# A change to a kernel

A Trainium2 kernel in Tile. Each change is traced through the code before it is run; then its result is given, and at the end why.

## The inputs

From the reference program:

~~~python
kernel_name = 'mk_xattn_ffn_d2_seqx_r4_4ac187'
~~~

The reference program's inputs, by name, type and shape:

~~~text
x: float32 [4, 1024, 256]
ctx_1024: float32 [4, 64, 256]
L0_xattn_conv_w: float32 [4, 256, 256]
L0_xattn_conv_b: float32 [256]
L0_ffn_routing_W: float32 [8, 256]
L0_ffn_expert_bias: float32 [8]
L0_ffn_sW1: float32 [256, 128]
L0_ffn_sb1: float32 [128]
L0_ffn_sW2: float32 [128, 256]
L0_ffn_sb2: float32 [256]
L0_ffn_rW1: float32 [8, 256, 128]
L0_ffn_rb1: float32 [8, 128]
L0_ffn_rW2: float32 [8, 128, 256]
L0_ffn_rb2: float32 [8, 256]
L1_xattn_Wq: float32 [256, 1024]
L1_xattn_bq: float32 [1024]
L1_xattn_Wk: float32 [256, 1024]
L1_xattn_bk: float32 [1024]
L1_xattn_Wv: float32 [256, 1024]
L1_xattn_bv: float32 [1024]
L1_xattn_Wo: float32 [1024, 256]
L1_xattn_bo: float32 [256]
L1_ffn_Wr: float32 [256, 8]
L1_ffn_W1: float32 [8, 256, 384]
L1_ffn_W2: float32 [8, 384, 256]
L1_ffn_W3: float32 [8, 256, 384]
~~~

## The kernel

This version passes the check below. Parts that the changes do not touch are left out, as marked.

~~~python
import math
from contextlib import ExitStack
import concourse.bass as bass
import concourse.tile as tile
from concourse import mybir
from concourse._compat import with_exitstack
from concourse.masks import make_identity
F32 = mybir.dt.float32
I32 = mybir.dt.int32
AF = mybir.ActivationFunctionType
ALU = mybir.AluOpType
AX = mybir.AxisListType
P = 128
B, T, D = 4, 1024, 256
NC = D // P
S = 64
GT = 4
GN = GT * P
E = 8
CONV = 512
RATE = 4
COMP = S // RATE
HEADS, HD = 16, 64
HP = HEADS // 2
HK = HEADS * S
HID = 384
NH = HID // P
# ... lines 28 to 39 stand in the diff
    for _ in main:
        next(side, None)
    for _ in side:
        pass
@with_exitstack
def kernel_body(
    ctx: ExitStack,
    tc: tile.TileContext,
    x: bass.AP,
    mem: bass.AP,
    conv_w: bass.AP,
    conv_b: bass.AP,
    routing_wT: bass.AP,
    expert_bias: bass.AP,
    sW1: bass.AP,
    sW2: bass.AP,
    rW1: bass.AP,
    rW2: bass.AP,
    b1T: bass.AP,
    sb2: bass.AP,
    rb2: bass.AP,
    WqT: bass.AP,
    bqT: bass.AP,
    Wk: bass.AP,
    bkT: bass.AP,
    Wv: bass.AP,
    bvT: bass.AP,
    Wo: bass.AP,
    bo: bass.AP,
    Wr: bass.AP,
    W1: bass.AP,
    W2: bass.AP,
    W3: bass.AP,
    out: bass.AP,
# ... lines 74 to 80 stand in the diff
    ps_o = ctx.enter_context(tc.tile_pool(name="ps_o", bufs=2, space=bass.MemoryType.PSUM))
    route = ctx.enter_context(tc.tile_pool(name="route", bufs=1))
    w0_stack = ctx.enter_context(ExitStack())
# ... lines 84 to 92 stand in the diff
    class Scratch:
        def __init__(self, b):
            self.b, self.at = b, 0
        def tile(self, shape, dtype, tag, name):
            dims = dict(zip("abc", shape[1:]))
            ap = spare(self.b, self.at, math.prod(dims.values()))[: shape[0]]
            self.at += math.prod(dims.values())
            return ap.rearrange(f"p ({' '.join(dims)}) -> p {' '.join(dims)}", **dims)
    def mm_tile(name):
# ... lines 102 to 108 stand in the diff
        xs = work0.tile([P, GT, D], F32, tag="xs", name=f"xs_{b}_{h}", bufs=3)
        lo, end = (COMP, CONV) if h == 0 else (CONV + S, T)
        full = (GT - 1) * P
        nc.sync.dma_start(xs[:, : GT - 1, :], x[b, lo : lo + full, :].rearrange("(j p) d -> p j d", p=P))
        nc.sync.dma_start(xs[: end - lo - full, GT - 1, :], x[b, lo + full : end, :])
        if h == 1:
            nc.sync.dma_start(xs[P - S :, GT - 1, :], mem[b])
        nc.sync.dma_start(xres[b][h], rows[b, h])
        xs_tiles[b, h] = xs
    l0_order = [(b, 1) for b in range(B)] + [(b, 0) for b in range(B)]
    for k in range(3):
        load_group(*l0_order[k])
    w1_0 = wpool.tile([P, E, NC, P], F32, tag="w1_0", name="w1_0")
    w2_0 = wpool.tile([P, E, D], F32, tag="w2_0", name="w2_0")
    b2_0 = wpool.tile([P, E, D], F32, tag="b2_0", name="b2_0")
    sw1 = work0.tile([P, NC, P], F32, tag="sw1", name="sw1", bufs=1)
# ... lines 125 to 128 left out
    rw_0 = work0.tile([P, NC, E], F32, tag="rw_0", name="rw_0", bufs=1)
# ... lines 130 to 135 left out
    nc.scalar.dma_start(sb2_r, sb2.unsqueeze(0))
# ... lines 137 to 140 left out
    half_c = const.tile([P, 2 * B * GT * 2], F32, tag="half_c", name="half_c")
    nc.gpsimd.memset(half_c, 0.5)
    before = const.tile([P, E, E], F32, tag="before", name="before")
# ... lines 144 to 146 left out
    wr_1 = const.tile([P, NC, E], F32, tag="wr_1", name="wr_1")
# ... lines 148 to 150 left out
    ones = const.tile([P, P], F32, tag="ones", name="ones")
    nc.gpsimd.memset(ones, 1.0)
    tri = const.tile([P, P], F32, tag="tri", name="tri")
    nc.gpsimd.memset(tri, 1.0)
    nc.gpsimd.affine_select(
        out=tri, in_=tri, compare_op=ALU.is_gt, fill=0.0, base=0, pattern=[[1, P]], channel_multiplier=-1
    )
    cap_c = const.tile([P, GT, E], F32, tag="cap_c", name="cap_c")
    for e in range(E):
        nc.gpsimd.memset(cap_c[:, :, e : e + 1], float(e * CAP))
    tile_i = const.tile([P, TILES], I32, tag="tile_i", name="tile_i")
    nc.gpsimd.iota(tile_i, [[1, TILES]], base=0, channel_multiplier=0)
    tile_n = const.tile([P, TILES], F32, tag="tile_n", name="tile_n")
    nc.gpsimd.tensor_copy(tile_n, tile_i)
    row_i = const.tile([P, 1], I32, tag="row_i", name="row_i")
    nc.gpsimd.iota(row_i, [[0, 1]], base=0, channel_multiplier=1)
    row_n = const.tile([P, 1], F32, tag="row_n", name="row_n")
    nc.gpsimd.tensor_copy(row_n, row_i)
    token_i = const.tile([P, 2 * B, GT], I32, tag="token_i", name="token_i")
    nc.gpsimd.iota(token_i.rearrange("p g j -> p (g j)"), [[P, 2 * B * GT]], base=0, channel_multiplier=1)
    last_rstd = []
    def ln_begin(src, parts, name):
# ... lines 173 to 176 left out
        n = len(parts)
        if min(parts) < P:
            nc.vector.memset(mv, 0.0)
        for j, p in enumerate(parts):
# ... lines 181 to 185 left out
    def ln_end(dst, src, parts, name, state, on_act=False):
        mv, rstd = state
        n = len(parts)
        if on_act:
            shift = small.tile([P, GT], F32, tag="shift", name=f"shift_{name}", bufs=4)
            nc.vector.scalar_tensor_tensor(shift[:, :n], mv[:, :n, 0], -1.0, rstd[:, :n], ALU.mult, ALU.mult)
            for j, p in enumerate(parts):
                nc.scalar.activation(
                    dst[:p, j, :], src[:p, j, :], AF.Identity, bias=shift[:p, j : j + 1], scale=rstd[:p, j : j + 1]
                )
            return
        for j, p in enumerate(parts):
            nc.vector.tensor_scalar(
                dst[:p, j, :], src[:p, j, :], mv[:p, j, 0:1], rstd[:p, j : j + 1], ALU.subtract, ALU.mult
# ... lines 200 to 207 stand in the diff
                nc.tensor.transpose(tr[:, j * P : (j + 1) * P], xn[:, j, c * P : (c + 1) * P], ident)
            nc.scalar.copy(xnT[:, c, :], tr)
        return xnT
    def gate_logits(xnT, w, name):
        ps = mm_tile(f"gl_{name}")
        for j in range(GT):
            for c in range(NC):
                nc.tensor.matmul(
                    ps[:, j * E : (j + 1) * E],
                    xnT[:, c, j * P : (j + 1) * P],
                    w[:, c, :],
                    start=(c == 0),
                    stop=(c == NC - 1),
                )
        return ps[:, : GT * E].rearrange("p (j e) -> p j e", e=E)
    def top2(a, name, each):
# ... lines 224 to 226 left out
        aj = a.unsqueeze(2).to_broadcast([P, GT, E, E])
        ae = a.unsqueeze(3).to_broadcast([P, GT, E, E])
        nc.vector.tensor_tensor(gt, aj, ae, ALU.is_gt)
        nc.vector.tensor_tensor(eq, aj, ae, ALU.is_equal)
        nc.vector.tensor_tensor(eq, eq, before.unsqueeze(1).to_broadcast([P, GT, E, E]), ALU.mult)
        nc.vector.tensor_tensor(gt, gt, eq, ALU.add)
        nc.vector.tensor_reduce(sel, gt, AX.X, ALU.add)
        for k in range(2):
# ... lines 235 to 242 stand in the diff
            self.n, self.pool = n, pool
            self.extra = EXTRA[n]
            self.xsorted = tc.dram_tile([ROWS, D + self.extra], F32, name=f"xsorted{n}")
            if self.extra:
                self.pos = self.keep([P, TILES], "pos")
            self.zero = self.keep([P, D + self.extra], "zero") if zero is None else zero
            nc.gpsimd.memset(self.zero, 0.0)
            self.pads = self.zero[:, D:]
            if not self.extra:
                self.ysorted = tc.dram_tile([TILES * P, D], F32, name=f"ysorted{n}")
                self.yrow = self.keep([P, 2 * B, GT, 2], "yrow", I32)
            self.choice = self.keep([P, 2 * B, GT, 2, E], "choice")
            self.row_of = self.keep([P, 2 * B, GT, 2], "row_of")
            self.logit = self.keep([P, 2 * B, GT, 2], "logit")
# ... lines 257 to 269 stand in the diff
        def keep(self, shape, name, dtype=F32):
# ... lines 271 to 277 stand in the diff
        yield
        cum = small.tile([P, GT, E], F32, tag="cum", name=f"cum_{name}")
        total = layer.keep([P, E], f"taken_{g}_")
        taken = layer.taken[-1]
        nc.vector.tensor_copy(cum[:, 0, :], taken)
        for j in range(GT):
            nc.vector.tensor_tensor(cum[:, j + 1, :] if j < GT - 1 else total, cum[:, j, :], sel[:, j, :], ALU.add)
        layer.taken.append(total)
        l2 = small.tile([P, GT, 2, E], F32, tag="l2", name=f"l2_{name}", bufs=1)
        nc.vector.tensor_tensor(l2, each, lg.unsqueeze(2).to_broadcast([P, GT, 2, E]), ALU.mult)
        nc.vector.tensor_reduce(layer.logit[:, g], l2, AX.X, ALU.add)
        ps = o_tile(f"rank_{name}")[:, : GT * E]
        nc.tensor.matmul(ps, tri, sel.rearrange("p j e -> p (j e)"), start=True, stop=False)
        nc.tensor.matmul(ps, ones, cum.rearrange("p j e -> p (j e)"), start=False, stop=True)
        yield
        place = small.tile([P, GT, E], F32, tag="place", name=f"place_{name}")
        nc.vector.tensor_tensor(place, ps.rearrange("p (j e) -> p j e", e=E), cap_c, ALU.add)
        mine = small.tile([P, GT, 2, E], F32, tag="mine", name=f"mine_{name}", bufs=1)
        nc.vector.tensor_tensor(mine, each, place.unsqueeze(2).to_broadcast([P, GT, 2, E]), ALU.mult)
        nc.vector.tensor_reduce(layer.row_of[:, g], mine, AX.X, ALU.add)
        slot = small.tile([P, GT, 2], I32, tag="slot", name=f"slot_{name}", bufs=3)
        nc.vector.tensor_copy(slot, layer.row_of[:, g])
        yield
        for j in range(GT):
            with tc.issue_after(last_rstd[-1].ins):
                for k in range(2):
                    dma = nc.gpsimd.indirect_dma_start(
                        out=layer.xsorted,
                        out_offset=bass.IndirectOffsetOnAxis(ap=slot[:, j, k : k + 1], axis=0),
# ... lines 307 to 313 stand in the diff
        for k in range(2):
            y = pool.tile([P, D], F32, tag="yk", name=f"yk{layer.n}_{g}{j}{k}", bufs=6)
            with tc.issue_after(last_rstd[-1].ins):
                nc.gpsimd.indirect_dma_start(
                    out=y,
                    out_offset=None,
                    in_=layer.ysorted,
                    in_offset=bass.IndirectOffsetOnAxis(ap=layer.yrow[:, g, j, k : k + 1], axis=0),
                )
# ... lines 323 to 329 stand in the diff
        for c in range(NC):
            nc.sync.dma_start(w1_0[:, :, c, :], rW1[:, c * P : (c + 1) * P, :].rearrange("e p f -> p e f"))
        tr = o_tile("b1r")[:E, :P]
        nc.tensor.transpose(tr, b1_c[:, :E], ident)
        b1r = spare(1, E * P, P)[:E]
        nc.scalar.copy(b1r, tr)
        yield
        nc.sync.dma_start(w2_0, rW2.rearrange("e p d -> p e d"))
        nc.sync.dma_start(b2_0, rb2.partition_broadcast(P))
        with tc.issue_after(last_rstd[-1].ins):
            for c in range(NC):
                nc.gpsimd.tensor_tensor(w1_0[:, :, c, :], w1_0[:, :, c, :], lastrow, ALU.subtract)
            nc.gpsimd.dma_start(w1_0[P - 1 :, :, NC - 1, :], b1r)
    def l0_memory(i):
        b, h = l0_order[i]
        xs = xs_tiles[b, h]
        parts = [P] * (GT - 1) + [P - COMP if h == 0 else P - S]
        state = ln_begin(xs, parts, f"m{i}")
        yield
        ln_end(xs, xs, parts, f"m{i}", state, on_act=True)
    def l0_norm(i):
        b, h = l0_order[i]
        xg, xs = xres[b][h], xs_tiles.pop((b, h))
        nc.vector.tensor_tensor(xg, xg, xs, ALU.add)
        xn = work0.tile([P, GT, D], F32, tag="xn", name=f"xn_a{i}", bufs=3)
        state = ln_begin(xg, [P] * GT, f"a{i}")
        yield
        ln_end(xn, xg, [P] * GT, f"a{i}", state, on_act=True)
        ready[0, i] = (xn, transposed(xn, f"a{i}", work0))
    def l0_logits(i):
        xn, xnT = ready.pop((0, i))
        gl = gate_logits(xnT, rw_0, f"a{i}")
        nc.gpsimd.memset(xn[:, :, D - 1 :], 1.0)
        ps = mm_tile(f"h_a{i}")
        for c in range(NC):
            nc.tensor.matmul(ps, sw1[:, c, :], xnT[:, c, :], start=(c == 0), stop=(c == NC - 1))
        sig = work0.tile([P, GN], F32, tag="sig", name=f"sig_a{i}")
        nc.scalar.activation(sig, ps, AF.Sigmoid, bias=sb1_c)
        ready[0, i] = (xn, gl, ps, sig)
    def l0_route(i):
        b, h = l0_order[i]
        xn, gl, ps, sig = ready.pop((0, i))
        lg = small.tile([P, GT, E], F32, tag="lg", name=f"lg_a{i}")
        nc.vector.tensor_tensor(lg, gl, eb_0.unsqueeze(1).to_broadcast([P, GT, E]), ALU.add)
        hT = work0.tile([P, GN], F32, tag="hT", name=f"hT_a{i}")
        nc.vector.scalar_tensor_tensor(hT, ps, sb1_c, sig, ALU.add, ALU.mult)
        ready[0, i] = hT
        yield
        yield from route_group(layer0, 2 * b + h, lg, xn, f"a{i}")
    def l0_shared(i):
        b, h = l0_order[i]
        xg, hT = xres[b][h], ready.pop((0, i))
        sums = []
        for j in range(0, GT, 2):
            po = mm_tile(f"y_a{i}_{j}")
            for k in range(2):
# ... lines 386 to 388 left out
                nc.tensor.matmul(y, ones[:1, :], sb2_r, start=False, stop=True)
            sums.append((po, xg[:, j : j + 2, :].rearrange("p j d -> p (j d)")))
        for po, both in sums:
            yield
            nc.vector.tensor_tensor(both, po, both, ALU.add)
# ... lines 394 to 411 left out
    def load_values(tab, i, n, top, engines):
        _, vals = nc.values_load_multi_w_load_instructions(
            tab[:, i : i + n], engines=engines, min_val=0, max_val=top, skip_runtime_bounds_check_because=WHY
        )
        return {i + k: v for k, v in enumerate(vals)}
    PE, DVE, SP = mybir.EngineType.PE, mybir.EngineType.DVE, mybir.EngineType.SP
    def l0_tiles(pool, table):
        first, offset = table
        step = 8
        rows, offs = {}, {}
# ... lines 422 to 425 left out
        def fetch(q):
# ... lines 427 to 431 left out
            xt = pool.tile([P, 2, D], F32, tag="xt", name=f"xt0_{q}", bufs=5)
# ... lines 433 to 435 left out
        def turn(q, xt):
            n = len(pairs[q])
            tr = mm_tile(f"xtr0_{q}")
            for k in range(n):
                for c in range(NC):
                    at = (k * NC + c) * P
# ... lines 442 to 445 left out
        def up(q, xT):
            n = len(pairs[q])
            ps = mm_tile(f"h0_{q}")[:, : n * P]
            for k, i in enumerate(pairs[q]):
                for c in range(NC):
                    w = w1[:, bass.ds(offs[i] + c * P, P)]
                    nc.tensor.matmul(
                        ps[:, k * P : (k + 1) * P], xT[:, k, c, :], w, start=(c == 0), stop=(c == NC - 1)
                    )
            sig = pool.tile([P, 2 * P], F32, tag="usig", name=f"usig0_{q}")
            u = pool.tile([P, 2 * P], F32, tag="u", name=f"u0_{q}")
            nc.scalar.activation(sig[:, : n * P], ps, AF.Sigmoid)
            nc.vector.tensor_tensor(u[:, : n * P], ps, sig[:, : n * P], ALU.mult)
# ... lines 459 to 467 left out
        def out_(q, uT):
# ... lines 469 to 471 left out
            for k, i in enumerate(pairs[q]):
                nc.tensor.matmul(
                    po[:, k * D : (k + 1) * D],
                    uT[:, k * P : (k + 1) * P],
                    w2[:, bass.ds(offs[i], D)],
# ... lines 477 to 479 left out
            for k, i in enumerate(pairs[q]):
                nc.vector.tensor_tensor(y[:, k, :], po[:, k * D : (k + 1) * D], b2[:, bass.ds(offs[i], D)], ALU.add)
            at = pairs[q][0] * P
            dst = layer0.ysorted[at : at + n * P, :].rearrange("(k p) d -> p k d", p=P)
            nc.sync.dma_start(dst, y[:, :n, :])
        ahead, last = 4, len(pairs)
        xts = {q: fetch(q) for q in range(ahead)}
        xTs = {q: turn(q, xts.pop(q)) for q in range(2)}
        uTs = {}
        for q in range(last + 1):
            if q + ahead < last:
                xts[q + ahead] = fetch(q + ahead)
# ... lines 492 to 499 left out
    def project(ctxT, w, bT, dst, name):
        for pr in range(HP):
            ps = mm_tile(f"{name}_{pr}")[:, :D]
            for c in range(NC):
                nc.tensor.matmul(
                    ps, w[:, c, pr * P : (pr + 1) * P], ctxT[:, c, :], start=(c == 0), stop=(c == NC - 1)
                )
            nc.scalar.activation(dst[:, pr, :], ps, AF.Identity, bias=bT[:, pr : pr + 1])
            yield
    def setup_keys(pool, ctxT, wk, wq, biases):
        kT = pool.tile([P, HP, B * S], F32, tag="kvT", name="kT")
        yield from project(ctxT, wk, biases[:, 1, :], kT, "k")
        last = pool.tile([P, HP, 1], F32, tag="last", name="last")
        nc.vector.tensor_copy(last, wq[:, :, D - 1 :])
        nc.vector.tensor_tensor(
# ... lines 515 to 521 stand in the diff
                for hh in range(2):
                    at = slice(hh * HD, (hh + 1) * HD)
                    ps = mm_tile(f"m_{pr}_{part}_{hh}")
                    for g in range(2):
                        w = wq[at, pr + g, part * P : (part + 1) * P]
                        nc.tensor.matmul(
                            ps[:, g * B * S : (g + 1) * B * S], w, kT[at, pr + g, :], start=True, stop=True
                        )
                    src = ps.rearrange("p (g b s) -> p g b s", g=2, b=B)
                    heads = slots[:, :, off + pr * P : off + (pr + 2) * P]
                    dst = heads.rearrange("p b (g h s) -> p g h b s", g=2, h=2)[:, :, hh]
                    nc.scalar.mul(dst, src, HD**-0.5)
                yield
    def setup_values(pool, ctxT, wv, wo, biases):
        vT = pool.tile([P, HP, B * S], F32, tag="kvT", name="vT")
        yield from project(ctxT, wv, biases[:, 2, :], vT, "v")
        for b in range(B):
            if b == 0:
                yield "v"
            for pr in range(0, HP, 2):
                for hh in range(2):
                    at = slice(hh * HD, (hh + 1) * HD)
                    ps = mm_tile(f"vo_{b}_{pr}_{hh}")
                    for g in range(2):
                        nc.tensor.matmul(
                            ps[at, g * D : (g + 1) * D],
                            vT[at, pr + g, b * S : (b + 1) * S],
                            wo[at, pr + g, :],
# ... lines 550 to 552 left out
                    dst = att(b, OFF_VO + pr * D, 2 * D, at)
                    if pr + hh == 0:
                        nc.vector.tensor_tensor(dst[:, :D], ps[at, :D], bo_bc[at, :], ALU.add)
                        nc.vector.tensor_copy(dst[:, D:], ps[at, D:])
                    else:
                        nc.scalar.copy(dst, ps[at, :])
                yield
# ... lines 560 to 566 stand in the diff
        ready[1, b, h] = transposed(xn, name, pool)
    def at_scores(pool, b, h, j):
        name = f"{b}{h}{j}"
        xnT = ready[1, b, h]
        L = pool.tile([P, HEADS, S], F32, tag="L", name=f"L_{name}", bufs=5)
        mx = small.tile([P, HEADS], F32, tag="mx", name=f"mx_{name}", bufs=4)
        sm = small.tile([P, HEADS], F32, tag="sm", name=f"sm_{name}", bufs=4)
        for half in range(2):
            ps = mm_tile(f"lg_{name}_{half}")
            for c in range(NC):
                m = att(b, OFF_M + c * HK + half * GN, GN)
                nc.tensor.matmul(
                    ps, xnT[:, c, j * P : (j + 1) * P], m, start=(c == 0), stop=(c == NC - 1)
                )
            heads = range(half * HP, (half + 1) * HP)
            nc.vector.tensor_reduce(
                mx[:, half * HP : (half + 1) * HP],
                ps.rearrange("p (g s) -> p g s", s=S),
# ... lines 585 to 588 left out
            for i, g in enumerate(heads):
                nc.scalar.activation(
                    L[:, g, :],
                    ps[:, i * S : (i + 1) * S],
# ... lines 593 to 597 left out
    def at_normalise(L, sm):
        nc.vector.reciprocal(sm, sm)
        nc.vector.tensor_tensor(L, L, sm.unsqueeze(2).to_broadcast([P, HEADS, S]), ALU.mult)
    def at_turn(pool, b, h, j, L):
        name = f"{b}{h}{j}"
        pT = pool.tile([P, HP, P], F32, tag="pT", name=f"pT_{name}")
        for half in range(2):
            tr = mm_tile(f"pt_{name}_{half}")
# ... lines 606 to 610 left out
    def at_out(b, h, j, pT):
        xg = xres[b][h]
        po = o_tile(f"ao_{b}{h}{j}")
        for pr in range(HP):
            nc.tensor.matmul(
                po,
                pT[:, pr, :],
                att(b, OFF_VO + pr * D, D),
                start=(pr == 0),
                stop=(pr == HP - 1),
            )
        nc.vector.tensor_tensor(xg[:, j, :], po, xg[:, j, :], ALU.add)
    def load_experts(n):
# ... lines 624 to 630 stand in the diff
            nc.sync.dma_start(part(OFF_W2, NH, D), W2[e].rearrange("(k p) d -> p k d", p=P))
    def l1_route(pool, b, h):
        name = f"c{b}{h}"
        xg = xres[b][h]
        g = 2 * b + h
        xn = pool.tile([P, GT, D + layer1.extra], F32, tag="xnr", name=f"xnr_{name}")
# ... lines 637 to 643 stand in the diff
        yield
        scatter = route_group(layer1, g, lg, xn, name)
        for _ in range(3):
            next(scatter)
        ex, lk = xn[:, :, D:], layer1.logit[:, g]
        w = small.tile([P, GT, 2], F32, tag="w", name=f"w_{name}")
        nc.vector.tensor_copy(ex[:, :, 0].bitcast(I32), token_i[:, g])
        nc.vector.tensor_copy(ex[:, :, 1], layer1.row_of[:, g, :, 0])
        nc.vector.tensor_tensor(w[:, :, 1], lk[:, :, 1], lk[:, :, 0], ALU.subtract)
        nc.scalar.activation(w[:, :, 1], w[:, :, 1], AF.Exp)
        nc.vector.tensor_scalar(w[:, :, 0], w[:, :, 1], 1.0, None, ALU.add)
        nc.vector.reciprocal(w[:, :, 0], w[:, :, 0])
# ... lines 656 to 679 stand in the diff
        upto = pool.tile([P, E, E], F32, tag="upto", name="upto")
# ... lines 681 to 710 stand in the diff
        shift = pool.tile([P, E], F32, tag="shift", name="shift")
        nc.vector.scalar_tensor_tensor(shift, begins, float(P), cap_c[:, 0, :], ALU.mult, ALU.subtract)
        k = 2 * B * GT * 2
        moved = pool.tile([P, k, E], F32, tag="moved", name="moved")
        at = pool.tile([P, k], F32, tag="at", name="at")
        nc.vector.tensor_tensor(
            moved,
            layer.choice.rearrange("p g j k e -> p (g j k) e"),
            shift.unsqueeze(1).to_broadcast([P, k, E]),
            ALU.mult,
        )
        nc.vector.tensor_reduce(at, moved, AX.X, ALU.add)
# ... lines 723 to 730 stand in the diff
            if i % step == 0:
                n = min(step, TILES - i)
# ... lines 733 to 739 stand in the diff
            tr = mm_tile(f"xtr_{i}")[:, :D]
            for c in range(NC):
                nc.tensor.transpose(tr[:, c * P : (c + 1) * P], xt[:, c * P : (c + 1) * P], ident)
            xT = pool.tile([P, NC, P], F32, tag="xT", name=f"xT_{i}", bufs=3)
            nc.scalar.copy(xT.rearrange("p c t -> p (c t)"), tr)
            return xT
        def up(i, xT):
# ... lines 747 to 755 stand in the diff
            nc.vector.tensor_tensor(u, u, ps_g, ALU.mult)
            return u
        def down(i, u):
            tr = mm_tile(f"utr_{i}")[:, :HID]
            for k in range(NH):
                nc.tensor.transpose(tr[:, k * P : (k + 1) * P], u[:, k * P : (k + 1) * P], ident)
# ... lines 762 to 764 left out
        def out_(i, uT):
            po = o_tile(f"yo_{i}")
            ex = exs.pop(i)
            wt = small.tile([P, 2], F32, tag="wt", name=f"wt_{i}", bufs=3)
            nc.vector.scalar_tensor_tensor(
                wt[:, :1], ex[:, 1:2], layer1.pos[:, i : i + 1], ex[:, 3:4], ALU.is_equal, ALU.mult
# ... lines 771 to 777 stand in the diff
            nc.gpsimd.indirect_dma_start(
                out=acc,
                out_offset=bass.IndirectOffsetOnAxis(ap=ex[:, :1].bitcast(I32), axis=0),
                in_=y,
                in_offset=None,
                compute_op=ALU.add,
            )
        ahead = 4
        xts = {i: fetch(i) for i in range(ahead)}
        xTs = {i: turn(i, xts.pop(i)) for i in range(2)}
        us, uTs = {}, {}
        for i in range(TILES + 1):
            if i + ahead < TILES:
# ... lines 791 to 796 stand in the diff
                xTs[i + 2] = turn(i + 2, xts.pop(i + 2))
            if i < TILES:
                uTs[i] = down(i, us.pop(i))
    ready = {}
    order = [(b, h) for b in range(B) for h in range(2)]
    setup_stack = ctx.enter_context(ExitStack())
    sp = setup_stack.enter_context(tc.tile_pool(name="setup", bufs=1, side="right"))
    def kv_weight(w, name):
        t = spare(B - 1, 0, NC * HK).rearrange("p (c f) -> p c f", c=NC)
        nc.sync.dma_start(t, w.rearrange("(c p) f -> p c f", p=P))
        return t
    def qo_weight(w, name):
        t = sp.tile([P, HP, D], F32, tag="wqo", name=name)
        nc.sync.dma_start(t, w.rearrange("(g p) d -> p g d", p=P))
        return t
    def setup():
        biases = sp.tile([P, 3, HP], F32, tag="biases", name="biases")
# ... lines 814 to 818 left out
        yield
        ctxT = sp.tile([P, NC, B * S], F32, tag="ctxT", name="ctxT")
        for c in range(NC):
# ... lines 822 to 825 left out
        yield
        yield from setup_keys(sp, ctxT, wk, wq, biases)
        wv, wo = kv_weight(Wv, "wv"), qo_weight(Wo, "wo")
        yield
        yield from setup_values(sp, ctxT, wv, wo, biases)
    also, held = setup(), []
    old = spare(2, 0, 2 * D).rearrange("p (k d) -> p k d", k=2)
    for b in range(B):
        nc.gpsimd.dma_start(old[(b % 2) * S : (b % 2 + 1) * S, b // 2, :], x[b, CONV : CONV + S, :])
    cw = spare(0, 0, RATE * NC * D).rearrange("p (r c o) -> p r c o", r=RATE, c=NC)
    nc.gpsimd.dma_start(cw, conv_w.rearrange("r (c p) o -> p r c o", p=P))
    cb = spare(2, 5 * D, D)[: B * COMP]
    nc.gpsimd.dma_start(cb, conv_b.partition_broadcast(B * COMP))
    comp = spare(2, 4 * D, D)[: B * COMP]
    def compress():
        layernorm(old, old, [P] * 2, "old")
        yield
        oldT = spare(2, 2 * D, 2 * D).rearrange("p (c t) -> p c t", c=NC)
        for c in range(NC):
# ... lines 845 to 849 left out
        steps = [(c, r) for c in range(NC) for r in range(RATE)]
        for c, r in steps:
            nc.tensor.matmul(
                po[: B * COMP, :],
# ... lines 854 to 858 left out
        yield
        nc.vector.tensor_tensor(comp, po[: B * COMP, :], cb, ALU.add)
    def step(gen):
        return next(gen, None)
    def fill(n):
        for _ in range(n):
            if not held:
                held.extend(k for k in [next(also)] if k)
    conv, experts = compress(), expert_weights()
    groups = len(l0_order)
    with tc.manual_schedule(engines={mybir.EngineType.DVE, mybir.EngineType.PE}):
        mem0, mem1, norm0 = l0_memory(0), l0_memory(1), l0_norm(0)
        for gen in (mem0, mem1, mem0, norm0, mem1, norm0, conv):
            step(gen)
        l0_logits(0)
        for i in range(groups):
            norm = l0_norm(i + 1) if i + 1 < groups else iter(())
            memory = l0_memory(i + 2) if i + 2 < groups else iter(())
            route_i = l0_route(i)
            if i == 1:
                step(conv)
            step(norm)
            if i + 3 < groups:
# ... lines 882 to 886 left out
            step(route_i)
            shared = l0_shared(i)
            step(shared)
            step(route_i)
            fill(0 if i == 0 else 2)
            step(norm)
            step(memory)
            step(route_i)
            step(shared)
            if i + 1 < groups:
                l0_logits(i + 1)
            if 0 < i < 3:
                step(experts)
            if i == 3:
                layer0.zero_spare()
            if i == 0:
                step(conv)
            step(route_i)
            step(memory)
            step(shared)
            if i > 0:
                for _ in behind:
                    pass
            behind = route_i
        for _ in behind:
            pass
# ... lines 913 to 915 left out
    with tc.tile_pool(name="tiles0", bufs=2) as lp:
        table = tile_table(layer0, Scratch(0))
        ends = next(table)
        for _ in table:
            pass
        l0_tiles(lp, ends)
        for _ in also:
            pass
        l0_weights()
# ... lines 925 to 936 stand in the diff
        lag = 2
        def feed(g):
            b, h = order[g]
            for half in range(2):
                for j in range(2):
                    combine(layer0, 2 * b + h, 2 * half + j, ap)
                yield
            yield from at_prep(ap, b, h)
        feeds = [feed(g) for g in range(groups)]
        routes = [l1_route(ap, b, h) for b, h in order]
        def go(gens, g):
            if 0 <= g < groups:
                next(gens[g], None)
        with tc.manual_schedule(engines={mybir.EngineType.PE, mybir.EngineType.Activation}):
            for _ in feeds[0]:
                pass
            go(feeds, 1)
            pending = []
            for t in range(len(tiles) + lag):
                g, s = divmod(t, GT)
                if t >= lag:
                    b, h, j, L, _ = pending.pop(0)
# ... lines 959 to 961 left out
                if s == 0:
                    go(routes, g - 2)
# ... lines 964 to 970 left out
                if s == 0:
                    go(feeds, g + 1)
                    go(routes, g - 2)
                elif s == 1:
                    go(feeds, g + 1)
                    for _ in range(2):
                        go(routes, g - 2)
                elif s == 2:
                    go(routes, g - 1)
                    for _ in range(2):
                        go(routes, g - 2)
                else:
# ... lines 983 to 994 stand in the diff
        nc.sync.dma_start(rows[at], acc[at, :])
def kernel(**inputs):
    import numpy as _np
    import concourse.bacc as _bacc
    from concourse.bass_utils import run_bass_kernel_spmd as _run
    a = {k: _np.asarray(v) for k, v in inputs.items()}
# ... lines 1001 to 1037 left out
    args.append(nc.dram_tensor("out_0_dram", (B, T, D), F32, kind="ExternalOutput").ap())
# ... lines 1039 to 1042 left out
~~~

## The check

Each version is built for the chip and then run in the instruction-level simulator with its race detector on. The run must end, and the outputs must be finite and agree with the reference within bounds. A version can fail by a data race, a semaphore race, a deadlock, NaN or inf, wrong values, a read of memory that it has not written, or a refusal by the build. The simulator fills memory that was never written with NaN and refuses most reads of bytes that still belong to an earlier tile. Tile gives a tile its slot at its first write; tiles of one tag take their slots in the order in which the code first writes them, while other ready work may be reordered; a deadlock over slots is found when the kernel is built. The race detector takes semaphore waits and drains, with what follows from them, as order. Queue order serves between TensorE's matmuls and transposes, except in the row-tile case below; on another engine it does not order a compute instruction's write after an earlier compute instruction's read, whatever the distance. It also counts as data races, when nothing orders them, two engines on one PSUM bank and 32-partition quadrant, reads included; two matmuls from different row tiles of one tiling mode into one bank and quadrant; and two Pool instructions in which different Q7 cores both read or both write the same 16 partitions, the cores being counted from each operand's start partition. A wait on an engine's compute instruction covers its earlier compute instructions. Most reads of SBUF or PSUM bytes last written under another tensor's name are refused, padding included.

## Change 1, to the kernel above

~~~diff
--- before.py
+++ after.py
@@ -28,12 +28,16 @@
 EPS = 1e-5
 OFF_M, OFF_VO = 0, NC * HK
 OFF_W3, OFF_W2, EXPERT = NC * HID, 2 * NC * HID, 2 * NC * HID + NH * D
+HEAD, HALF = 5, GT * D
 SLOT = max(OFF_VO + HP * D, 2 * EXPERT)
+SLOTS = HEAD * HALF + (B - 1) * SLOT
+TAIL = SLOTS + OFF_VO + HP * D
 WHY = "worked out from counts, which cannot leave these bounds"
 N = B * T
 CAP = N + P
 TILES = (2 * N + E * (P - 1)) // P
 SPARE = TILES - 2 * N // P
+EARLY, SEEN = 16, 5
 ROWS = E * CAP + SPARE * P
 EXTRA = (0, 4)
 def interleave(main, side):
@@ -74,7 +78,6 @@
 ):
     nc = tc.nc
     const = ctx.enter_context(tc.tile_pool(name="const", bufs=1))
-    xpool = ctx.enter_context(tc.tile_pool(name="xres", bufs=1))
     bigpool = ctx.enter_context(tc.tile_pool(name="big", bufs=1))
     small = ctx.enter_context(tc.tile_pool(name="small", bufs=2))
     ps_mm = ctx.enter_context(tc.tile_pool(name="ps_mm", bufs=6, space=bass.MemoryType.PSUM))
@@ -84,9 +87,9 @@
     wpool = w0_stack.enter_context(tc.tile_pool(name="w0", bufs=1))
     a_stack = w0_stack.enter_context(ExitStack())
     work0 = a_stack.enter_context(tc.tile_pool(name="work0", bufs=2))
-    big = bigpool.tile([P, B * SLOT], F32, tag="big", name="big")
+    big = bigpool.tile([P, TAIL + (2 * B - HEAD) * HALF], F32, tag="big", name="big")
     def att(b, lo, n, parts=slice(None)):
-        at = b * SLOT + lo
+        at = HEAD * HALF + b * SLOT + lo
         return big[parts, at : at + n]
     def spare(b, lo, n):
         return att(b, OFF_VO + lo, n)
@@ -102,7 +105,10 @@
         return ps_mm.tile([P, GN], F32, tag="mm", name=name)
     def o_tile(name):
         return ps_o.tile([P, D], F32, tag="o", name=name)
-    xres = [[xpool.tile([P, GT, D], F32, tag=f"x{b}{h}", name=f"x_{b}_{h}") for h in range(2)] for b in range(B)]
+    def half_batch(g):
+        at = g * HALF if g < HEAD else TAIL + (g - HEAD) * HALF
+        return big[:, at : at + HALF].rearrange("p (j d) -> p j d", d=D)
+    xres = [[half_batch(2 * b + h) for h in range(2)] for b in range(B)]
     rows = x.rearrange("b (h j p) d -> b h p j d", h=2, p=P)
     xs_tiles = {}
     def load_group(b, h):
@@ -200,8 +206,8 @@
             )
     def layernorm(dst, src, parts, name):
         ln_end(dst, src, parts, name, ln_begin(src, parts, name))
-    def transposed(xn, name, pool, tag="xnT"):
-        xnT = pool.tile([P, NC, GN], F32, tag=tag, name=f"xnT_{name}")
+    def transposed(xn, name, pool, tag="xnT", bufs=None):
+        xnT = pool.tile([P, NC, GN], F32, tag=tag, name=f"xnT_{name}", bufs=bufs)
         for c in range(NC):
             tr = mm_tile(f"tr_{name}_{c}")
             for j in range(GT):
@@ -235,8 +241,10 @@
             nc.vector.tensor_scalar(each[:, :, k, :], sel, float(k), None, ALU.is_equal)
         nc.vector.tensor_scalar(sel, sel, 2.0, None, ALU.is_lt)
         return sel
-    def unordered(inst, group):
+    def unordered(inst, group, other=None):
         tc.declare_no_dep(inst.ins, group=group, reason="disjoint rows")
+        if other:
+            tc.declare_no_dep(inst.ins, group=other, reason="disjoint rows")
         tc.add_to_no_dep_group(group, inst.ins)
     class Layer:
         def __init__(self, n, offsets, pool, zero=None):
@@ -257,13 +265,15 @@
             if n == 0:
                 self.weight = self.keep([P, 2 * B, GT, 2], "weight")
             self.first, self.offset = self.keep([1, TILES], "first", I32), self.keep([1, TILES], "offset", I32)
+            self.done = None
             self.behind = self.keep([1, E], "behind", I32)
             self.taken = [self.keep([P, E], "taken")]
             nc.gpsimd.memset(self.taken[0], 0.0)
-            self.last_off = sum(offsets)
+            self.last_off, self.base = max(offsets), offsets[0]
             self.off_c = self.keep([1, E], "off_c")
             for e in range(E):
-                nc.gpsimd.memset(self.off_c[:, e : e + 1], float((offsets + [0])[e]))
+                step = offsets[e + 1] - offsets[e] if e < E - 1 else 0
+                nc.gpsimd.memset(self.off_c[:, e : e + 1], float(step))
         def zero_spare(self):
             for k in range(SPARE):
                 self.zero_rows(E * CAP + k * P)
@@ -271,7 +281,7 @@
             return self.pool.tile(shape, dtype, tag=f"{name}{self.n}", name=f"{name}{self.n}")
         def zero_rows(self, at):
             rows = self.xsorted[at : at + P, :] if isinstance(at, int) else self.xsorted[bass.ds(at, P), :]
-            unordered(nc.sync.dma_start(rows, self.zero), f"scatter{self.n}")
+            unordered(nc.sync.dma_start(rows, self.zero), f"scatter{self.n}", f"fetch{self.n}")
     def route_group(layer, g, lg, xn, name):
         each = layer.choice[:, g]
         sel = top2(lg, name, each)
@@ -307,7 +317,7 @@
                         in_=xn[:, j, : D + layer.extra],
                         in_offset=None,
                     )
-                    unordered(dma, f"scatter{layer.n}")
+                    unordered(dma, f"scatter{layer.n}", f"fetch{layer.n}")
             yield
     def combine(layer, g, j, pool):
         xg = xres[g // 2][g % 2]
@@ -323,7 +333,7 @@
             nc.vector.scalar_tensor_tensor(
                 xg[:, j, :], y, layer.weight[:, g, j, k : k + 1], xg[:, j, :], ALU.mult, ALU.add
             )
-    layer0 = Layer(0, [NC * P] * (E - 1), route, spare(2, 6 * D, D + EXTRA[0]))
+    layer0 = Layer(0, [e * NC * P for e in range(E)], route, spare(2, 6 * D, D + EXTRA[0]))
     def expert_weights():
         lastrow = spare(1, 0, E * P).rearrange("p (e f) -> p e f", e=E)
         nc.sync.dma_start(lastrow, rW1[:, D - 1, :].partition_broadcast(P))
@@ -515,7 +525,7 @@
             wq[:, :, : D - 1], wq[:, :, : D - 1], last.to_broadcast([P, HP, D - 1]), ALU.subtract
         )
         nc.vector.tensor_copy(wq[:, :, D - 1 :], biases[:, 0, :].unsqueeze(2))
-        slots = big.rearrange("p (b n) -> p b n", b=B)
+        slots = big[:, HEAD * HALF : HEAD * HALF + B * SLOT].rearrange("p (b n) -> p b n", b=B)
         for pr in range(0, HP, 2):
             for part in range(NC):
                 off = OFF_M + part * HK
@@ -560,7 +570,7 @@
     def at_prep(pool, b, h):
         name = f"b{b}{h}"
         xg = xres[b][h]
-        xn = pool.tile([P, GT, D], F32, tag="xn", name=f"xn_{name}")
+        xn = pool.tile([P, GT, D], F32, tag="xn", name=f"xn_{name}", bufs=1)
         layernorm(xn, xg, [P] * GT, name)
         nc.vector.memset(xn[:, :, D - 1 :], 1.0)
         yield
@@ -624,7 +634,7 @@
         for i in range(2):
             e = 2 * n + i
             def part(lo, k, f):
-                at = n * SLOT + i * EXPERT + lo
+                at = places[n] + i * EXPERT + lo
                 return big[:, at : at + k * f].rearrange("p (c f) -> p c f", f=f)
             nc.sync.dma_start(part(0, NC, HID), W1[e].rearrange("(c p) f -> p c f", p=P))
             nc.sync.dma_start(part(OFF_W3, NC, HID), W3[e].rearrange("(c p) f -> p c f", p=P))
@@ -637,7 +647,7 @@
         layernorm(xn[:, :, :D], xg, [P] * GT, name)
         nc.sync.dma_start(acc[g * GN : (g + 1) * GN, :].rearrange("(j p) d -> p j d", p=P), xg)
         yield
-        xnT = transposed(xn, name, pool, "xnrT")
+        xnT = transposed(xn, name, pool, "xnrT", 1)
         yield
         lg = small.tile([P, GT, E], F32, tag="lg", name=f"lg_{name}")
         nc.vector.tensor_copy(lg, gate_logits(xnT, wr_1, name))
@@ -656,24 +666,42 @@
         nc.vector.tensor_tensor(ex[:, :, 2], w[:, :, 1], w[:, :, 0], ALU.mult)
         nc.vector.tensor_tensor(ex[:, :, 3], w[:, :, 0], ex[:, :, 2], ALU.subtract)
         yield from scatter
-    def tile_table(layer, pool):
+    def tile_table(layer, pool, early=False):
+        lo, n = (0, EARLY) if early else (EARLY if layer.done is not None else 0, TILES)
+        n -= lo
         ps = o_tile("counts")[:, :E]
-        nc.tensor.matmul(ps, ones, layer.taken[-1], start=True, stop=True)
+        nc.tensor.matmul(ps, ones, layer.taken[SEEN] if early else layer.taken[-1], start=True, stop=True)
         count = pool.tile([P, E], F32, tag="count", name="count")
         nc.vector.tensor_copy(count, ps)
-        behind_f = pool.tile([1, E], F32, tag="behind_f", name="behind_f")
-        behind = layer.behind
-        nc.vector.tensor_tensor(behind_f, count[:1], cap_c[:1, 0, :], ALU.add)
-        nc.vector.tensor_copy(behind, behind_f)
-        for v in load_values(behind, 0, E, E * CAP - P, [SP]).values():
-            layer.zero_rows(v)
+        if not early:
+            behind_f = pool.tile([1, E], F32, tag="behind_f", name="behind_f")
+            behind = layer.behind
+            nc.vector.tensor_tensor(behind_f, count[:1], cap_c[:1, 0, :], ALU.add)
+            nc.vector.tensor_copy(behind, behind_f)
+            for v in load_values(behind, 0, E, E * CAP - P, [SP]).values():
+                layer.zero_rows(v)
         tiles_of = pool.tile([P, E], F32, tag="tiles_of", name="tiles_of")
         more = pool.tile([P, E, N // P], F32, tag="more", name="more")
-        starts = tile_n[:, : N // P].unsqueeze(1).to_broadcast([P, E, N // P])
+        if early:
+            starts = tile_n[:, 1 : N // P + 1].unsqueeze(1).to_broadcast([P, E, N // P])
+        else:
+            starts = tile_n[:, : N // P].unsqueeze(1).to_broadcast([P, E, N // P])
         nc.vector.scalar_tensor_tensor(
-            more, starts, float(P), count.unsqueeze(2).to_broadcast([P, E, N // P]), ALU.mult, ALU.is_lt
+            more,
+            starts,
+            float(P),
+            count.unsqueeze(2).to_broadcast([P, E, N // P]),
+            ALU.mult,
+            ALU.is_le if early else ALU.is_lt,
         )
         nc.vector.tensor_reduce(tiles_of, more, AX.X, ALU.add)
+        skip = pool.tile([P, E], F32, tag="skip", name="skip")
+        nc.vector.tensor_scalar(skip, tiles_of, -float(P), float(CAP), ALU.mult, ALU.add)
+        if not early and layer.done is not None:
+            nc.vector.tensor_tensor(tiles_of, tiles_of, layer.done, ALU.subtract)
+            nc.vector.scalar_tensor_tensor(
+                skip[:, : E - 1], layer.done[:, 1:], float(P), skip[:, : E - 1], ALU.mult, ALU.add
+            )
         begins = pool.tile([P, E], F32, tag="begins", name="begins")
         parts = P if layer.extra else 1
         ends = pool.tile([parts, E], F32, tag="ends", name="ends")
@@ -681,30 +709,34 @@
         nc.vector.tensor_tensor(upto, before, tiles_of.unsqueeze(1).to_broadcast([P, E, E]), ALU.mult)
         nc.vector.tensor_reduce(begins, upto, AX.X, ALU.add)
         nc.vector.tensor_tensor(ends, begins[:parts], tiles_of[:parts], ALU.add)
-        past = pool.tile([parts, TILES, E], F32, tag="past", name="past")
+        past = pool.tile([parts, n, E], F32, tag="past", name="past")
         nc.vector.tensor_tensor(
             past,
-            ends.unsqueeze(1).to_broadcast([parts, TILES, E]),
-            tile_n[:parts].unsqueeze(2).to_broadcast([parts, TILES, E]),
+            ends.unsqueeze(1).to_broadcast([parts, n, E]),
+            tile_n[:parts, :n].unsqueeze(2).to_broadcast([parts, n, E]),
             ALU.is_le,
         )
-        skip = pool.tile([parts, E], F32, tag="skip", name="skip")
-        nc.vector.tensor_scalar(skip, tiles_of[:parts], -float(P), float(CAP), ALU.mult, ALU.add)
-        prod = pool.tile([parts, TILES, E], F32, tag="prod", name="prod")
-        tab = pool.tile([parts, TILES], F32, tag="tab", name="tab")
-        first, offset = layer.first, layer.offset
-        nc.vector.tensor_tensor(prod, past, skip.unsqueeze(1).to_broadcast([parts, TILES, E]), ALU.mult)
+        prod = pool.tile([parts, n, E], F32, tag="prod", name="prod")
+        tab = pool.tile([parts, n], F32, tag="tab", name="tab")
+        first, offset = layer.first[:, lo : lo + n], layer.offset[:, lo : lo + n]
+        nc.vector.tensor_tensor(prod, past, skip[:parts].unsqueeze(1).to_broadcast([parts, n, E]), ALU.mult)
         nc.vector.tensor_reduce(tab, prod, AX.X, ALU.add)
-        nc.vector.scalar_tensor_tensor(tab, tile_n[:parts], float(P), tab, ALU.mult, ALU.add)
+        nc.vector.scalar_tensor_tensor(tab, tile_n[:parts, :n], float(P), tab, ALU.mult, ALU.add)
+        if not early and layer.done is not None:
+            nc.vector.scalar_tensor_tensor(
+                tab, layer.done[:, :1].to_broadcast([P, n]), float(P), tab, ALU.mult, ALU.add
+            )
         nc.vector.tensor_copy(first, tab[:1])
-        off = pool.tile([1, TILES], F32, tag="off", name="off")
-        nc.vector.tensor_tensor(
-            prod[:1], past[:1], layer.off_c.unsqueeze(1).to_broadcast([1, TILES, E]), ALU.mult
-        )
+        off = pool.tile([1, n], F32, tag="off", name="off")
+        nc.vector.tensor_tensor(prod[:1], past[:1], layer.off_c.unsqueeze(1).to_broadcast([1, n, E]), ALU.mult)
         nc.vector.tensor_reduce(off, prod[:1], AX.X, ALU.add)
-        nc.vector.tensor_copy(offset, off)
+        nc.vector.tensor_scalar(offset, off, float(layer.base), None, ALU.add)
         if layer.extra:
-            nc.vector.tensor_scalar(layer.pos, tab, row_n, None, ALU.add)
+            nc.vector.tensor_scalar(layer.pos[:, lo : lo + n], tab, row_n, None, ALU.add)
+        if early:
+            layer.done = layer.keep([P, E], "done")
+            nc.vector.tensor_scalar(begins, begins, -1.0, float(EARLY), ALU.mult, ALU.add)
+            nc.vector.scalar_tensor_tensor(layer.done, begins, 0.0, tiles_of, ALU.max, ALU.min)
         yield first, offset
         if layer.extra:
             return
@@ -723,8 +755,9 @@
         nc.vector.tensor_tensor(
             layer.yrow.rearrange("p g j k -> p (g j k)"), at, layer.row_of.rearrange("p g j k -> p (g j k)"), ALU.add
         )
-    def l1_tiles(pool, table):
-        first, offset = table
+    def l1_tiles(pool, between):
+        first, offset = layer1.first, layer1.offset
+        weights = big[:, :SLOTS]
         step = 8
         rows, offs, exs = {}, {}, {}
         def fetch(i):
@@ -733,7 +766,9 @@
                 rows.update(load_values(first, i, n, ROWS - P, [SP]))
                 offs.update(load_values(offset, i, n, layer1.last_off, [PE]))
             xt = pool.tile([P, D + layer1.extra], F32, tag="xt", name=f"xt_{i}", bufs=8)
-            nc.sync.dma_start(xt, layer1.xsorted[bass.ds(rows[i], P), :])
+            dma = nc.sync.dma_start(xt, layer1.xsorted[bass.ds(rows[i], P), :])
+            if i < EARLY:
+                tc.add_to_no_dep_group("fetch1", dma.ins)
             return xt
         def turn(i, xt):
             exs[i] = xt[:, D:]
@@ -747,9 +782,9 @@
             ps_h, ps_g = mm_tile(f"h_{i}")[:, :HID], mm_tile(f"g_{i}")[:, :HID]
             for ps, lo in ((ps_h, 0), (ps_g, OFF_W3)):
                 for c in range(NC):
-                    w = big[:, bass.ds(offs[i] + lo + c * HID, HID)]
+                    w = weights[:, bass.ds(offs[i] + lo + c * HID, HID)]
                     nc.tensor.matmul(ps, xT[:, c, :], w, start=(c == 0), stop=(c == NC - 1))
-            sig = pool.tile([P, HID], F32, tag="usig", name=f"usig_{i}")
+            sig = pool.tile([P, HID], F32, tag="usig", name=f"usig_{i}", bufs=1)
             u = pool.tile([P, HID], F32, tag="u", name=f"u_{i}")
             nc.scalar.activation(sig, ps_h, AF.Sigmoid)
             nc.vector.tensor_tensor(u, ps_h, sig, ALU.mult)
@@ -771,7 +806,7 @@
             )
             nc.vector.tensor_tensor(wt[:, 1:], wt[:, :1], ex[:, 2:3], ALU.add)
             for k in range(NH):
-                w = big[:, bass.ds(offs[i] + OFF_W2 + k * D, D)]
+                w = weights[:, bass.ds(offs[i] + OFF_W2 + k * D, D)]
                 nc.tensor.matmul(po, uT[:, k, :], w, start=(k == 0), stop=(k == NH - 1))
             y = pool.tile([P, D], F32, tag="y", name=f"y_{i}", bufs=4)
             nc.vector.tensor_scalar(y, po, wt[:, 1:], None, ALU.mult)
@@ -791,6 +826,7 @@
                 xts[i + ahead] = fetch(i + ahead)
             if i < TILES:
                 us[i] = up(i, xTs.pop(i))
+            next(between, None)
             if i > 0:
                 out_(i - 1, uTs.pop(i - 1))
             if i + 2 < TILES:
@@ -925,12 +961,14 @@
     w0_stack.close()
     setup_stack.close()
     route1 = ctx.enter_context(tc.tile_pool(name="route1", bufs=1))
-    layer1 = Layer(1, [EXPERT + (SLOT - 2 * EXPERT if e % 2 else 0) for e in range(E - 1)], route1)
+    places = [HEAD * HALF + n * SLOT for n in range(B - 1)] + [0]
+    layer1 = Layer(1, [places[e // 2] + e % 2 * EXPERT for e in range(E)], route1)
     acc = tc.dram_tile([N + P, D], F32, name="acc")
     nc.gpsimd.iota(layer1.pads[:, :1].bitcast(I32), [[0, 1]], base=N, channel_multiplier=1)
     nc.gpsimd.memset(layer1.pads[:, 1:2], -1.0)
     layer1.zero_spare()
     tp = ctx.enter_context(tc.tile_pool(name="table", bufs=1, side="right"))
+    lp = ctx.enter_context(tc.tile_pool(name="l1", bufs=2, side="right"))
     with tc.tile_pool(name="att", bufs=2) as ap:
         tiles = [(b, h, j) for b, h in order for j in range(GT)]
         groups = len(order)
@@ -983,12 +1021,23 @@
                     go(feeds, g + 2)
                 if s == 2 and g % 2 == 0 and 0 < g < groups:
                     load_experts(g // 2 - 1)
-            load_experts(B - 1)
-            for g in range(groups):
-                for _ in routes[g]:
+                if (g, s) == (groups - 1, 0):
+                    load_experts(B - 1)
+                if (g, s) == (SEEN + 2, 2):
+                    for _ in tile_table(layer1, tp, early=True):
+                        pass
+            for _ in routes[-2]:
+                pass
+            def rest():
+                for _ in range(4):
+                    yield next(routes[-1])
+                for _ in routes[-1]:
                     pass
-    with tc.tile_pool(name="l1", bufs=2) as lp:
-        l1_tiles(lp, next(tile_table(layer1, tp)))
+                yield
+                for _ in tile_table(layer1, tp):
+                    pass
+            next(routes[-1])
+            l1_tiles(lp, rest())
     rows = out.rearrange("b t d -> (b t) d")
     for g in range(2 * B):
         at = slice(g * GN, (g + 1) * GN)
~~~

### Trace

1. Hunks in order.
- Constants: `HALF`=1024, `HEAD*HALF`=5120, `EXPERT`=768·2+768=2304, `SLOT`=max(4096,4608)=4608, `SLOTS`=18944, `TAIL`=23040, `TILES`=(8192+1016)//128=71, `SPARE`=7, `CAP`=4224.
- `xpool` is removed; `big` grows to 23040+3072=26112 floats; `att` shifts by 5120; `xres` becomes views of `big`.
- `transposed` takes `bufs`; `unordered` takes `other`; scatters and zero rows declare no dependency on group `fetch{n}`.
- `Layer`: `offsets` are absolute; `off_c` holds steps; new `base`, `done`.
- `slots` is re-sliced; `xn`, `xnrT`, `usig` go to one buffer.
- `load_experts` uses `places`=[5120, 9728, 14336, 0].
- `tile_table` gains an early form of 16 tiles.
- `l1_tiles` reads `weights = big[:, :SLOTS]`, takes `between`, and runs inside pool `att` and the manual schedule; `l1` opens before `att`.

2. Layout of `big`. Halves 0–4 lie at 0–5120. Attention slot b lies at 5120+4608b; batch 3 starts at 18944=`SLOTS` and uses 4096, ending at 23040=`TAIL`. Halves 5–7 lie at 23040–26112. `slots` spans to 23552, but `setup_keys` writes only `off + pr*P` below 2048 within each slot, so half 5 is untouched. Scratch(0) in batch 0's spare area gains `skip` on 128 partitions with the same 8 columns; its total stays as it was.

3. Do the last experts overwrite live data? `load_experts(B - 1)` writes 0–4608, halves 0 to 4. It is traced at t=28 (g=7, s=0). Route 4 takes `go(routes, g - 1)` at g=5, s=2, where `acc[...]` is stored from `xg`; attention on group 4 ended at t=21. All readers of half 4 are traced earlier on the same tile `big`, so the DMA follows them. Loads n=0,1,2 at g=2,4,6, s=2 replace batches 0,1,2, as before. The dynamic reads of `weights` cover 0–18944, which excludes batch 3's attention data and halves 5–7; floats 4608–5120 are old half-4 values, written under `big`.

4. Offsets. Layer 1 offsets are 5120, 7424, 9728, 12032, 14336, 16640, 0, 2304; steps 2304 ×5, −16640, 2304, 0; `offset` = `base` + prefix sum returns these. `last_off`=16640, and 16640+2304=18944 fits `weights` exactly. Layer 0: `base`=0, max 1792, equal to the old sum 7·256.

5. Early table. `taken[SEEN]` is the total after groups 0–4, 5120 assignments. `is_le` on starts 1..32 gives floor(count/128). The full tiles number at least (5120−1016)/128 > 32, so all 16 early tiles hold only real rows. `done` = min(max(16−begins,0), tiles_of), summing to 16. Late table: remaining tiles ≤ 71−16=55=n. First row for expert 0 is 128·(i+done0); after expert e the sum adds CAP −128·tiles_e +128·done_{e+1}, while i itself counts remaining tiles. Test: expert 0 with 10 tiles, done0=10; expert 1 done1=6. Late i=0: remaining0=0, past0=1; tab = 0 + (CAP −1280 +768) + 1280 = CAP+768, row of expert 1's tile 6. With expert 0 at 12 tiles, i=2: 256 + (CAP−1536+768) + 1280 = CAP+768, which agrees. Past the last expert the sum is 8·CAP +128(i + 16 − Σtiles), with i+16 ≤ 70 and Σtiles ≥ 64: at most spare tile 6, inside `ROWS`.

6. Is `taken[5]` present at (7,2)? Route 4 is stepped from g=5 s=2 through g=6, so its `layer.taken.append` is long past; routes 5 and 6 only extend the list.

7. No-dependency group. `tc.add_to_no_dep_group("fetch1", dma.ins)` adds fetches i<16; later scatters declare no dependency on them. Those scatters write ranks at or above the counts of groups 0–4, the fetches read ranks below, so rows are disjoint. `zero_rows(v)` writes from count upward, likewise disjoint. The fetch itself declares nothing, so it still waits on scatters traced before it (groups 0–6). Whether a declaration made against a then-empty group also covers later members is a builder matter; if it did, the fetch would lose its wait on earlier scatters. The printed use, declare then add, indicates it covers earlier members only. How the race detector treats dynamic rows depends on real addresses, which are disjoint.

8. Generator count for route 7. Yields of `l1_route`: 1 after the store, 2 after the transpose, 3 after logits, then `yield from scatter` with GT=4 yields: 7 in all. Route 7 gets one `go` at g=8? The loop ends at t=33 (g=8, s=1), so `go(routes, g - 1)` at s=2 never reaches it. `next(routes[-1])` is yield 1, `rest` takes yields 2–5 at i=0..3, i=4 drains the remainder, i=5 runs the late table. No StopIteration arises. Fetch 16 is traced at i=12, with its `load_values` block 16–23, after the late table at i=5. Blocks 0 and 8 lie wholly in the early 16.

9. Ordering of acc. `acc` for group 7 is stored in `next(routes[-1])` before any `out_`; accumulating scatters on `acc` come after in trace order. Early tiles touch tokens of groups 0–4 only. A tile belongs to one expert, so the indices of its real tokens are unique; padding rows take theirs from the `iota` on `layer1.pads`, a different one from N up for each row.

10. PSUM slots. `mm` has 6 buffers. In `l1_tiles` `ps_h`, `ps_g` are released by DVE within `up`. At i=0 `transposed` takes two, evacuated by ScalarE at once; at i=1 the gate logits are copied at once. `rank_` `o_tile` is written at i=2 with its reader `place` in the same step (three `next(scatter)` in a row). `counts` is copied immediately. No tile is held over a later same-tag write beyond its buffers. With `usig` at 1, sig i+1 waits on DVE `u` of i, which needs only earlier ScalarE and PE work. `xn` at 1: written by layernorm of feed g+1 after the transposes of feed g; the lines stepping feeds are partly left out, but feed g+1 finishes at s=1 before feed g+2 begins at s=3. `xnrT` at 1: route transposes are followed by logits at the next step of the same route, before the next route's transposes.

11. Table tags. `tp` has one buffer; early and late tiles share tags, sized to the larger, and each late tile is written before it is read. `skip` now is written from `tiles_of` before the subtraction, as step 5 assumes. `tensor_scalar` into I32 `offset` on DVE converts exact integers below 2^24. `layer.done` is allocated in `route1` while `att` is open above it; `taken_` tiles already do so through symbolic tags.

12. Space in the attention phase, bytes per partition. `big` 104448, against 73728+32768=106496 before. `att`: L 20480, pT 8192, xnT 8192, xn 4096, xnr 8320, xnrT 4096, yk 6144 = 59520. `l1`: xt 8·1056=8448, xT 3072, usig 1536, u 3072, uT 3072, y 4096 ≈ 23300. `table`: more 1024, past and prod 1760 each, small rest ≈ 5300. Subtotal ≈ 192600. `route` and `route1` about 4 and 5 KiB, `const` about 4 KiB, `small` about 6 KiB: near 212000 against about 212992 usable (the Trainium skill, "SBUF — State Buffer"). Several declarations are left out, so the byte total cannot be closed; the three buffer reductions save 9728 bytes.

13. Weighing. The index arithmetic, layout and generator counts close. No certain fault was found. Possible ones, in order: SBUF overflow at build (step 12), then a race on `xsorted` (step 7). The riskiest new access is the early fetch beside route 7's scatters, closed by floor-counted tiles from `layer.taken[SEEN]`. The forecast is a pass.

Verdict before the run: it passes the check (chance of passing: 62 in 100).

### Result

The version passed the check. It also gave the right result on a Trainium2 chip.

## Why change 1 passed

A near version read memory that it had not written, or went out of bounds:

~~~text
RuntimeError: Attempt to read data for sbuf tensor big_79 (id: 6) accessed memory that's uninitialized
~~~

From that version to this one:

~~~diff
--- before.py
+++ after.py
@@ -526,5 +526,5 @@
         )
         nc.vector.tensor_copy(wq[:, :, D - 1 :], biases[:, 0, :].unsqueeze(2))
-        slots = big.rearrange("p (b n) -> p b n", b=B)
+        slots = big[:, HEAD * HALF : HEAD * HALF + B * SLOT].rearrange("p (b n) -> p b n", b=B)
         for pr in range(0, HP, 2):
             for part in range(NC):
~~~

The change grows `big` to 26112 floats per partition and moves the attention slots: `att` now addresses `HEAD * HALF + b * SLOT + lo`, that is 5120 + 4608·b. `setup_keys` does not go through `att`; it writes the key matrices through its own view `slots`, while `at_scores` reads them with `att(b, OFF_M + c * HK + half * GN, GN)`. The two views must agree.

The line that keeps them equal is `slots = big[:, HEAD * HALF : HEAD * HALF + B * SLOT].rearrange(...)`: base 5120, stride 4608. Writes stay below 2048 in each slot, so the view's overlap with half 5 (23040 to 23552) is not written through it.

The near version kept `big.rearrange("p (b n) -> p b n", b=B)`: base 0, stride 26112/4 = 6528. It writes 0–2048, 6528–8576, 13056–15104 and 19584–21632. Batch 0's scores read 5120–7168, and no printed line writes 5120–6528 before that. The message reports an uninitialized read of `big_79`; it names no instruction, so the reader is likely the first `at_scores` matmul, on 5120–5632. The old line was right before the change because `big` was exactly `B * SLOT` long from base 0.

The rule, that unwritten memory may as a rule not be read, comes from the message; the offsets come from the code. The near version on a chip: not run.

The trace in hindsight. Step 2 decided it, placing `slots` on the layout that `att` uses, though it did not set writer against reader.

Step 7 is false in "scatters traced before it (groups 0–6)": group 7's first scatters are traced no later than i=2 and fetch 7 at i=3, so fetches 7 to 15 also follow scatters of group 7. The rows remain disjoint.

Step 10's "feed g+1 finishes at s=1" rested on left-out lines: the printed ones reach only the third of four steps there. Step 3's t=21, step 8's claim that route 7 was unstarted, and step 12's total also rested on left-out lines.

The result settles both doubts: the build found space, and no race on `xsorted` was reported.

To carry over. When a change resizes a shared tile or shifts its base offset, find every view that derives its stride from the tile's whole length, such as a `rearrange` on the full tile, and compute its offsets against those of the helper that reads the same data.
